# A change to a kernel

A Trainium2 kernel in raw Bass. Each change is traced through the code before it is run; then its result is given, and at the end why.

## The inputs

From the reference program:

~~~python
kernel_name = 'mk_cond_seq_d1_seqx_r4_0da689'
~~~

The reference program's inputs, by name, type and shape:

~~~text
x: float32 [16, 256, 256]
condB_t: float32 [16]
L0_cond_W1: float32 [128, 512]
L0_cond_b1: float32 [512]
L0_cond_W2: float32 [512, 512]
L0_cond_b2: float32 [512]
L0_cond_Wsc: float32 [512, 256]
L0_cond_bsc: float32 [256]
L0_cond_Wsh: float32 [512, 256]
L0_cond_bsh: float32 [256]
L0_cond_gamma: float32 [256, 256]
L0_cond_beta: float32 [256, 256]
L0_cond_W_in: float32 [256, 256]
L0_cond_b_in: float32 [256]
L0_cond_W_out: float32 [256, 256]
L0_cond_b_out: float32 [256]
~~~

## The kernel

This version passes the check below.

~~~python
from contextlib import ExitStack
import math
import numpy as np
import concourse.bass as bass
from concourse import mybir
F32 = mybir.dt.float32
BF16 = mybir.dt.bfloat16
ALU = mybir.AluOpType
ACT = mybir.ActivationFunctionType
AX = mybir.AxisListType
P = 128
B, S, D = 16, 256, 256
E = 128
H = 4 * E
C = D // P
KH = H // P
BP = 2
NP = B // BP
EPS = 1e-5
assert C == 2
GROUPS = ((0, 1), (1, 2), (2, 3), (3, 5), (5, 7), (7, NP))
CHAIN_OF_STEP = {0: 2, 1: 3, 3: 4, 5: 5}
N_WARM = 12
POOL_ONLY = (4, 6)
PRODUCTS = ["Y0", "Y1"] + [f"{layer}{p + 2 if layer == 'Y' else p}" for p in range(NP - 2) for layer in "YO"] + [f"O{NP - 2}", f"O{NP - 1}"]
ACCUMULATORS = 3
WARM_AFTER = 4
WARM_BETWEEN = 2
TURN_1 = 6.25
TURN_2 = 17.0 / 512.0
TURN_3 = 2.0 * math.pi - TURN_1 - TURN_2
ROUND = 1.5 * 2.0 ** 23
PI_BELOW = 3.1415925
COL_B1, COL_B2, COL_BSC, COL_BSH, COL_BIN, COL_BOUT = 0, KH, 2 * KH, 2 * KH + C, 2 * KH + 2 * C, 2 * KH + 3 * C
N_BIAS = 2 * KH + 4 * C
COL_FREQ, COL_TURNS, COL_PHASE = 0, 1, 2
def build(nc, x, t, w1, w2, wsc, wsh, biases, gamma, beta, w_in, w_out, enc, out):
    with ExitStack() as ctx:
        def sb(name, shape, dt=F32):
            return ctx.enter_context(nc.sbuf_tensor(name, shape, dt))
        def sem(name):
            return ctx.enter_context(nc.semaphore(name))
        x_sb = sb("x_sb", [P, NP, C, BP, S])
        act1 = sb("act1", [P, NP, C, BP, S])
        act2 = sb("act2", [P, NP, C, BP, S])
        o_sb = sb("o_sb", [P, NP, C, BP, S])
        squares = sb("squares", [P, S], BF16)
        w1_sb = sb("w1_sb", [P, H])
        w2_sb = sb("w2_sb", [P, KH, H])
        wss_sb = sb("wss_sb", [P, KH, 2, D])
        win_sb = sb("win_sb", [P, C, D])
        wout_sb = sb("wout_sb", [P, C, D])
        gamma_sb = sb("gamma_sb", [P, C, S])
        beta_sb = sb("beta_sb", [P, C, S])
        bias_sb = sb("bias_sb", [P, N_BIAS])
        enc_sb = sb("enc_sb", [P, 3])
        t_sb = sb("t_sb", [P, B])
        mean_w = sb("mean_w", [P, P])
        wsum = sb("wsum", [P, C])
        wmean = sb("wmean", [P, C])
        minus_half = sb("minus_half", [P, B])
        zeros = sb("zeros", [P, 512], BF16)
        angle = sb("angle", [P, B])
        turns = sb("turns", [P, B])
        h0 = sb("h0", [P, B])
        h1 = sb("h1", [P, KH, B])
        h2 = sb("h2", [P, KH, B])
        cond = sb("cond", [P, 2, C, B])
        mean_b = sb("mean_b", [P, 1])
        b_in_c = sb("b_in_c", [P, C])
        bn = sb("bn", [P, B, 6])
        part = sb("part", [P, B, 2])
        dev = sb("dev", [P, B])
        dev2 = sb("dev2", [P, B])
        neg_m1 = sb("neg_m1", [P, B])
        var1 = sb("var1", [P, B])
        rstd1 = sb("rstd1", [P, B])
        rowsum = sb("rowsum", [P, NP, C, BP])
        shift2 = sb("shift2", [P, NP, C, BP])
        wrow = sb("wrow", [P, NP, C, BP])
        wrow_sum = sb("wrow_sum", [P, NP, BP])
        sumsq = sb("sumsq", [P, NP, C, BP])
        sumsq_sum = sb("sumsq_sum", [P, NP, BP])
        var2 = sb("var2", [P, NP, BP])
        rstd2 = sb("rstd2", [P, NP, BP])
        big = [ctx.enter_context(nc.psum_tensor(f"big{i}", [P, C, BP * S], F32)) for i in range(ACCUMULATORS)]
        stat1 = ctx.enter_context(nc.psum_tensor("stat1", [P, 512], F32))
        stat2 = ctx.enter_context(nc.psum_tensor("stat2", [P, 512], F32))
        t_in, enc_in, w1_in, bias_in, w2_in = sem("t_in"), sem("enc_in"), sem("w1_in"), sem("bias_in"), sem("w2_in")
        wsc_in, wsh_in, win_in, wout_in = sem("wsc_in"), sem("wsh_in"), sem("win_in"), sem("wout_in")
        gamma_in, beta_in = sem("gamma_in"), sem("beta_in")
        x_in = [sem(f"x_in{p}") for p in range(NP)]
        out_done = sem("out_done")
        enc_step = sem("enc_step")
        zeros_set, consts_set = sem("zeros_set"), sem("consts_set")
        h0_ready, h1_mm, h1_ready = sem("h0_ready"), sem("h1_mm"), sem("h1_ready")
        h2_mm, h2_ready, cond_mm, cond_ready = sem("h2_mm"), sem("h2_ready"), sem("cond_mm"), sem("cond_ready")
        wsum_ready, wmean_ready = sem("wsum_ready"), sem("wmean_ready")
        mean_b_mm, mean_b_ready, b_in_c_ready = sem("mean_b_mm"), sem("mean_b_ready"), sem("b_in_c_ready")
        bn_done, part_ready = sem("bn_done"), sem("part_ready")
        mean1_mm, dev_ready, dev2_ready = sem("mean1_mm"), sem("dev_ready"), sem("dev2_ready")
        negm1_ready, var1_mm, var1_ready = sem("negm1_ready"), sem("var1_mm"), sem("var1_ready")
        rstd1_ready, centred, scaled, z1_ready = sem("rstd1_ready"), sem("centred"), sem("scaled"), sem("z1_ready")
        scaled_first, z1_first_ready = sem("scaled_first"), sem("z1_first_ready")
        act1_ready, mean2_mm, y_mm = sem("act1_ready"), sem("mean2_mm"), sem("y_mm")
        wrow_ready, wrow_sum_ready, sumsq_sum_ready = sem("wrow_ready"), sem("wrow_sum_ready"), sem("sumsq_sum_ready")
        shift2_ready, squared, var2_mm, var2_ready = sem("shift2_ready"), sem("squared"), sem("var2_mm"), sem("var2_ready")
        rstd2_ready, weighted, z2_ready, act2_ready = sem("rstd2_ready"), sem("weighted"), sem("z2_ready"), sem("act2_ready")
        o_mm, o_ready = sem("o_mm"), sem("o_ready")
        def bias_col(col, k=0):
            return bias_sb[:, col + k:col + k + 1]
        def pool_batches(p):
            return range(BP) if p in POOL_ONLY else range(1, BP)
        def pool_count(p):
            return sum(len(pool_batches(q)) for q in range(p))
        def dve_count(p):
            return BP * p - pool_count(p)
        def y_slot(p):
            return big[PRODUCTS.index(f"Y{p}") % ACCUMULATORS]
        def o_slot(p):
            return big[PRODUCTS.index(f"O{p}") % ACCUMULATORS]
        def wait_accumulator(pe, name):
            n = PRODUCTS.index(name)
            if n >= ACCUMULATORS:
                last = PRODUCTS[n - ACCUMULATORS]
                q = int(last[1:])
                if last[0] == "Y":
                    pe.wait_ge(weighted, C * BP * (q + 1))
                else:
                    pe.wait_ge(o_ready, C * (q + 1))
        block = ctx.enter_context(nc.Block())
        @block.sync
        def _(sp):
            def load_x(p):
                sp.dma_start(x_sb[:, p], x[p]).then_inc(x_in[p], 16)
            sp.dma_start(t_sb[:], t.rearrange("(a b) -> a b", a=1).to_broadcast([P, B])).then_inc(t_in, 16)
            sp.dma_start(enc_sb[:], enc).then_inc(enc_in, 16)
            sp.dma_start(bias_sb[:], biases).then_inc(bias_in, 16)
            sp.dma_start(w1_sb[:], w1).then_inc(w1_in, 16)
            sp.dma_start(w2_sb[:], w2.rearrange("(k p) n -> p k n", p=P)).then_inc(w2_in, 16)
            load_x(0)
            sp.dma_start(wss_sb[:, :, 0, :], wsc.rearrange("(k p) n -> p k n", p=P)).then_inc(wsc_in, 16)
            sp.dma_start(wss_sb[:, :, 1, :], wsh.rearrange("(k p) n -> p k n", p=P)).then_inc(wsh_in, 16)
            load_x(1)
            sp.dma_start(gamma_sb[:], gamma).then_inc(gamma_in, 16)
            sp.dma_start(beta_sb[:], beta).then_inc(beta_in, 16)
            sp.dma_start(win_sb[:], w_in.rearrange("(k p) n -> p k n", p=P)).then_inc(win_in, 16)
            load_x(2)
            load_x(3)
            sp.dma_start(wout_sb[:], w_out.rearrange("(k p) n -> p k n", p=P)).then_inc(wout_in, 16)
            for p in range(4, NP):
                load_x(p)
            for p in range(NP):
                for c in range(C):
                    sp.wait_ge(o_ready, C * p + c + 1)
                    sp.dma_start(out[p, :, c], o_sb[:, p, c]).then_inc(out_done, 16)
            sp.wait_ge(out_done, 16 * C * NP)
        @block.gpsimd
        def _(pool):
            nc.gpsimd.memset(minus_half[:], -0.5)
            nc.gpsimd.memset(mean_w[:], 1.0 / P).then_inc(consts_set, 1)
            pool.wait_ge(consts_set, 1)
            def layer1_rstd(g):
                lo, hi = BP * GROUPS[g][0], BP * GROUPS[g][1]
                pool.wait_ge(var1_ready, g + 1)
                nc.gpsimd.tensor_tensor(rstd1[:, lo:hi], var1[:, lo:hi], minus_half[:, lo:hi], ALU.pow).then_inc(rstd1_ready, 1)
            def layer1_input(p):
                if p == 0:
                    pool.wait_ge(gamma_in, 16)
                    pool.wait_ge(beta_in, 16)
                for n, b in enumerate(pool_batches(p)):
                    pool.wait_ge(centred, pool_count(p) + n + 1)
                    nc.gpsimd.tensor_tensor(act1[:, p, :, b], act1[:, p, :, b], gamma_sb[:], ALU.mult).then_inc(scaled, 1)
                for n, b in enumerate(pool_batches(p)):
                    pool.wait_ge(scaled, pool_count(p) + n + 1)
                    nc.gpsimd.tensor_tensor(act1[:, p, :, b], act1[:, p, :, b], beta_sb[:], ALU.add).then_inc(z1_ready, 1)
            def layer2_rstd(p):
                pool.wait_ge(var2_ready, p + 1)
                nc.gpsimd.tensor_tensor(rstd2[:, p], var2[:, p], minus_half[:, 0:BP], ALU.pow).then_inc(rstd2_ready, 1)
            for p in range(3):
                layer1_rstd(p)
                layer1_input(p)
            layer1_rstd(3)
            for p in range(NP):
                if CHAIN_OF_STEP.get(p + 1, 0) > 3:
                    layer1_rstd(CHAIN_OF_STEP[p + 1])
                layer2_rstd(p)
                if p + 3 < NP:
                    layer1_input(p + 3)
        @block.scalar
        def _(act):
            nc.scalar.preload_act_table_set("silu_and_others")
            act.wait_ge(enc_step, 8)
            nc.scalar.activation(h0[:], angle[:], ACT.Sin).then_inc(h0_ready, 1)
            act.wait_ge(h1_mm, 1)
            act.wait_ge(bias_in, 16)
            for k in range(KH):
                nc.scalar.activation(h1[:, k], big[0][:, 0, k * B:(k + 1) * B], ACT.Silu,
                                     bias=bias_col(COL_B1, k)).then_inc(h1_ready, 1)
            def modulated_silu(buf, p, b, c, **kw):
                i = BP * p + b
                return nc.scalar.activation(buf[:, c, b], buf[:, c, b], ACT.Silu, bias=cond[:, 1, c, i:i + 1],
                                            scale=cond[:, 0, c, i:i + 1], **kw)
            def activate1(p):
                act.wait_ge(z1_ready, pool_count(p + 1))
                act.wait_ge(z1_first_ready, dve_count(p + 1))
                for c in range(C):
                    for b in range(BP):
                        modulated_silu(act1[:, p], p, b, c,
                                       accum_out=rowsum[:, p, c, b:b + 1]).then_inc(act1_ready, 1)
            def square2(p):
                act.wait_ge(shift2_ready, p + 1)
                for c in range(C):
                    act.wait_ge(y_mm, C * p + c + 1)
                    for b in range(BP):
                        if C * BP * p + BP * c + b:
                            act.wait_ge(squared, C * BP * p + BP * c + b)
                        nc.scalar.activation(squares[:], y_slot(p)[:, c, b * S:(b + 1) * S], ACT.Square,
                                             bias=shift2[:, p, c, b:b + 1],
                                             accum_out=sumsq[:, p, c, b:b + 1]).then_inc(squared, 1)
            def activate2(p):
                for b in range(BP):
                    act.wait_ge(z2_ready, BP * p + b + 1)
                    for c in range(C):
                        modulated_silu(act2[:, p], p, b, c).then_inc(act2_ready, 1)
            act.wait_ge(cond_ready, 1)
            activate1(0)
            activate1(1)
            for p in range(NP):
                square2(p)
                if p > 0:
                    activate2(p - 1)
                if p + 2 < NP:
                    activate1(p + 2)
            activate2(NP - 1)
        @block.vector
        def _(dve):
            nc.vector.memset(zeros[:], 0.0).then_inc(zeros_set, 1)
            dve.wait_ge(t_in, 16)
            dve.wait_ge(enc_in, 16)
            nc.vector.tensor_scalar(angle[:], t_sb[:], 5000.0, enc_sb[:, COL_FREQ:COL_FREQ + 1],
                                    ALU.mult, ALU.mult).then_inc(enc_step, 1)
            dve.wait_ge(enc_step, 1)
            nc.vector.tensor_scalar(turns[:], angle[:], 1.0 / (2.0 * math.pi), enc_sb[:, COL_TURNS:COL_TURNS + 1],
                                    ALU.mult, ALU.add).then_inc(enc_step, 1)
            dve.wait_ge(enc_step, 2)
            nc.vector.tensor_scalar(turns[:], turns[:], ROUND, -ROUND, ALU.add, ALU.add).then_inc(enc_step, 1)
            for n, part_of_turn in enumerate((TURN_1, TURN_2, TURN_3)):
                dve.wait_ge(enc_step, 3 + n)
                nc.vector.scalar_tensor_tensor(angle[:], turns[:], -part_of_turn, angle[:],
                                               ALU.mult, ALU.add).then_inc(enc_step, 1)
            dve.wait_ge(enc_step, 6)
            nc.vector.tensor_scalar(angle[:], angle[:], enc_sb[:, COL_PHASE:COL_PHASE + 1], PI_BELOW,
                                    ALU.add, ALU.min).then_inc(enc_step, 1)
            dve.wait_ge(enc_step, 7)
            nc.vector.tensor_scalar(angle[:], angle[:], -PI_BELOW, None, ALU.max).then_inc(enc_step, 1)
            def stats1(p):
                dve.wait_ge(x_in[p], 16)
                for b in range(BP * p, BP * (p + 1)):
                    nc.vector.bn_stats(bn[:, b], x_sb[:, p, :, b % BP]).then_inc(bn_done, 1)
                for b in range(BP * p, BP * (p + 1)):
                    dve.wait_ge(bn_done, b + 1)
                    nc.vector.bn_aggr(part[:, b], bn[:, b]).then_inc(part_ready, 1)
            def stats1_deviation(g):
                lo, hi = BP * GROUPS[g][0], BP * GROUPS[g][1]
                dve.wait_ge(mean1_mm, g + 1)
                nc.vector.tensor_tensor(dev[:, lo:hi], part[:, lo:hi, 0], stat1[:, lo:hi], ALU.subtract).then_inc(dev_ready, 1)
                nc.vector.tensor_scalar(neg_m1[:, lo:hi], stat1[:, lo:hi], -1.0, None, ALU.mult).then_inc(negm1_ready, 1)
                dve.wait_ge(dev_ready, g + 1)
                nc.vector.tensor_tensor(dev2[:, lo:hi], dev[:, lo:hi], dev[:, lo:hi], ALU.mult).then_inc(dev2_ready, 1)
            def stats1_variance(g):
                lo, hi = BP * GROUPS[g][0], BP * GROUPS[g][1]
                dve.wait_ge(var1_mm, g + 1)
                nc.vector.tensor_scalar(var1[:, lo:hi], stat1[:, lo:hi], EPS, None, ALU.add).then_inc(var1_ready, 1)
            def group_of(p):
                return next(n for n, (lo, hi) in enumerate(GROUPS) if lo <= p < hi)
            def centre1(p):
                dve.wait_ge(rstd1_ready, group_of(p) + 1)
                dve.wait_ge(negm1_ready, group_of(p) + 1)
                for b in pool_batches(p):
                    i = BP * p + b
                    nc.vector.tensor_scalar(act1[:, p, :, b], x_sb[:, p, :, b], neg_m1[:, i:i + 1], rstd1[:, i:i + 1],
                                            ALU.add, ALU.mult).then_inc(centred, 1)
            def weigh_first(p):
                if p == 0:
                    dve.wait_ge(gamma_in, 16)
                    dve.wait_ge(beta_in, 16)
                dve.wait_ge(negm1_ready, group_of(p) + 1)
                nc.vector.scalar_tensor_tensor(act1[:, p, :, 0], x_sb[:, p, :, 0], neg_m1[:, BP * p:BP * p + 1], gamma_sb[:],
                                               ALU.add, ALU.mult).then_inc(scaled_first, 1)
                dve.wait_ge(rstd1_ready, group_of(p) + 1)
                dve.wait_ge(scaled_first, dve_count(p + 1))
                nc.vector.scalar_tensor_tensor(act1[:, p, :, 0], act1[:, p, :, 0], rstd1[:, BP * p:BP * p + 1], beta_sb[:],
                                               ALU.mult, ALU.add).then_inc(z1_first_ready, 1)
            def mean2_partial(p):
                dve.wait_ge(act1_ready, C * BP * (p + 1))
                nc.vector.tensor_tensor(wrow[:, p], rowsum[:, p], wmean[:].unsqueeze(2).to_broadcast([P, C, BP]),
                                        ALU.mult).then_inc(wrow_ready, 1)
                dve.wait_ge(wrow_ready, p + 1)
                nc.vector.tensor_tensor(wrow_sum[:, p], wrow[:, p, 0], wrow[:, p, 1], ALU.add).then_inc(wrow_sum_ready, 1)
            def mean_shift2(p):
                dve.wait_ge(mean2_mm, p + 1)
                nc.vector.tensor_tensor(shift2[:, p], b_in_c[:].unsqueeze(2).to_broadcast([P, C, BP]),
                                        stat2[:, 0:BP].unsqueeze(1).to_broadcast([P, C, BP]),
                                        ALU.subtract).then_inc(shift2_ready, 1)
            def variance2(p):
                dve.wait_ge(var2_mm, p + 1)
                nc.vector.tensor_scalar(var2[:, p], stat2[:, 0:BP], float(P) / (S * D), EPS,
                                        ALU.mult, ALU.add).then_inc(var2_ready, 1)
            def sum_squares2(p):
                dve.wait_ge(squared, C * BP * (p + 1))
                nc.vector.tensor_tensor(sumsq_sum[:, p], sumsq[:, p, 0], sumsq[:, p, 1], ALU.add).then_inc(sumsq_sum_ready, 1)
            def weight2(p):
                for c in range(C):
                    for b in range(BP):
                        nc.vector.scalar_tensor_tensor(act2[:, p, c, b], y_slot(p)[:, c, b * S:(b + 1) * S],
                                                       shift2[:, p, c, b:b + 1], gamma_sb[:, c],
                                                       ALU.add, ALU.mult).then_inc(weighted, 1)
            def normalise2(p):
                dve.wait_ge(rstd2_ready, p + 1)
                dve.wait_ge(weighted, C * BP * (p + 1))
                for b in range(BP):
                    nc.vector.scalar_tensor_tensor(act2[:, p, :, b], act2[:, p, :, b], rstd2[:, p, b:b + 1],
                                                   beta_sb[:], ALU.mult, ALU.add).then_inc(z2_ready, 1)
            def finish(p):
                for c in range(C):
                    dve.wait_ge(o_mm, C * p + c + 1)
                    nc.vector.scalar_tensor_tensor(o_sb[:, p, c].rearrange("q b s -> q (b s)"), o_slot(p)[:, c],
                                                   bias_col(COL_BOUT, c),
                                                   x_sb[:, p, c].rearrange("q b s -> q (b s)"),
                                                   ALU.add, ALU.add).then_inc(o_ready, 1)
            stats1(0)
            stats1_deviation(0)
            stats1_variance(0)
            dve.wait_ge(bias_in, 16)
            dve.wait_ge(h2_mm, 1)
            nc.vector.tensor_tensor(h2[:], big[1][:, 0, 0:KH * B].rearrange("p (k b) -> p k b", k=KH),
                                    bias_sb[:, COL_B2:COL_B2 + KH].unsqueeze(2).to_broadcast([P, KH, B]),
                                    ALU.add).then_inc(h2_ready, 1)
            centre1(0)
            stats1(1)
            weigh_first(0)
            stats1_deviation(1)
            dve.wait_ge(mean_b_mm, 1)
            nc.vector.tensor_scalar(mean_b[:], stat2[:, 0:1], 1.0 / C, None, ALU.mult).then_inc(mean_b_ready, 1)
            dve.wait_ge(win_in, 16)
            nc.vector.tensor_reduce(wsum[:], win_sb[:], AX.X, ALU.add).then_inc(wsum_ready, 1)
            dve.wait_ge(mean_b_ready, 1)
            nc.vector.tensor_scalar(b_in_c[:], bias_sb[:, COL_BIN:COL_BIN + C], mean_b[:, 0:1], None,
                                    ALU.subtract).then_inc(b_in_c_ready, 1)
            dve.wait_ge(wsum_ready, 1)
            nc.vector.tensor_scalar(wmean[:], wsum[:], float(P) / (S * D), None, ALU.mult).then_inc(wmean_ready, 1)
            stats1(2)
            stats1_variance(1)
            dve.wait_ge(cond_mm, 1)
            nc.vector.tensor_tensor(cond[:].rearrange("p a c b -> p (a c) b"),
                                    big[2][:, 0, 0:2 * C * B].rearrange("p (k b) -> p k b", k=2 * C),
                                    bias_sb[:, COL_BSC:COL_BSC + 2 * C].unsqueeze(2).to_broadcast([P, 2 * C, B]),
                                    ALU.add).then_inc(cond_ready, 1)
            stats1_deviation(2)
            centre1(1)
            weigh_first(1)
            dve.wait_ge(wmean_ready, 1)
            dve.wait_ge(b_in_c_ready, 1)
            mean2_partial(0)
            stats1(3)
            stats1_variance(2)
            mean_shift2(0)
            stats1(4)
            centre1(2)
            mean2_partial(1)
            weigh_first(2)
            mean_shift2(1)
            stats1_deviation(3)
            sum_squares2(0)
            stats1(5)
            weight2(0)
            stats1_variance(3)
            variance2(0)
            mean2_partial(2)
            centre1(3)
            normalise2(0)
            mean_shift2(2)
            sum_squares2(1)
            weigh_first(3)
            weight2(1)
            centre1(4)
            variance2(1)
            mean2_partial(3)
            stats1(6)
            normalise2(1)
            mean_shift2(3)
            stats1_deviation(4)
            sum_squares2(2)
            weight2(2)
            stats1_variance(4)
            variance2(2)
            finish(0)
            stats1(7)
            mean2_partial(4)
            centre1(5)
            weigh_first(5)
            normalise2(2)
            sum_squares2(3)
            weight2(3)
            for p in range(4, NP):
                mean_shift2(p)
                if CHAIN_OF_STEP.get(p):
                    stats1_deviation(CHAIN_OF_STEP[p])
                finish(p - 3)
                if CHAIN_OF_STEP.get(p):
                    stats1_variance(CHAIN_OF_STEP[p])
                variance2(p - 1)
                if p + 2 < NP:
                    centre1(p + 2)
                    if p + 2 not in POOL_ONLY:
                        weigh_first(p + 2)
                if p + 1 < NP:
                    mean2_partial(p + 1)
                normalise2(p - 1)
                sum_squares2(p)
                weight2(p)
            variance2(NP - 1)
            finish(NP - 3)
            normalise2(NP - 1)
            finish(NP - 2)
            finish(NP - 1)
        @block.tensor
        def _(pe):
            def warm(n):
                for _ in range(n):
                    nc.tensor.matmul(big[2][:, 1], zeros[:, 0:P], zeros[:], start=True, stop=True)
            def mean1(g):
                lo, hi = BP * GROUPS[g][0], BP * GROUPS[g][1]
                if g > 0:
                    pe.wait_ge(var1_ready, g)
                pe.wait_ge(part_ready, hi)
                nc.tensor.matmul(stat1[:, lo:hi], mean_w[:], part[:, lo:hi, 0], start=True, stop=True).then_inc(mean1_mm, 1)
            def variance1(g):
                lo, hi = BP * GROUPS[g][0], BP * GROUPS[g][1]
                pe.wait_ge(negm1_ready, g + 1)
                pe.wait_ge(dev2_ready, g + 1)
                nc.tensor.matmul(stat1[:, lo:hi], mean_w[:], part[:, lo:hi, 1], start=True, stop=False)
                nc.tensor.matmul(stat1[:, lo:hi], mean_w[:], dev2[:, lo:hi], start=False, stop=True).then_inc(var1_mm, 1)
            def product(acc, w, act_in, c, chunk_wait=None):
                for k in range(C):
                    if chunk_wait is not None:
                        chunk_wait(k)
                    mm = nc.tensor.matmul(acc[:, c], w[:, k, c * P:(c + 1) * P],
                                          act_in[:, k].rearrange("p b s -> p (b s)"),
                                          start=(k == 0), stop=(k == C - 1))
                return mm
            def mean2(p):
                pe.wait_ge(wrow_sum_ready, p + 1)
                if p == 0:
                    pe.wait_ge(mean_b_ready, 1)
                elif p == 1:
                    pe.wait_ge(shift2_ready, 1)
                else:
                    pe.wait_ge(var2_ready, p - 1)
                nc.tensor.matmul(stat2[:, 0:BP], mean_w[:], wrow_sum[:, p], start=True, stop=True).then_inc(mean2_mm, 1)
            def variance2(p):
                if p < NP - 1:
                    pe.wait_ge(shift2_ready, p + 2)
                else:
                    pe.wait_ge(var2_ready, p)
                pe.wait_ge(sumsq_sum_ready, p + 1)
                nc.tensor.matmul(stat2[:, 0:BP], mean_w[:], sumsq_sum[:, p], start=True, stop=True).then_inc(var2_mm, 1)
            def layer2(p, c):
                if c == 0:
                    wait_accumulator(pe, f"O{p}")
                    pe.wait_ge(act2_ready, C * BP * (p + 1))
                    if p == 0:
                        pe.wait_ge(wout_in, 16)
                product(o_slot(p), wout_sb, act2[:, p], c).then_inc(o_mm, 1)
            pe.wait_ge(zeros_set, 1)
            warm(N_WARM)
            pe.wait_ge(h0_ready, 1)
            pe.wait_ge(w1_in, 16)
            for n in range(KH):
                mm = nc.tensor.matmul(big[0][:, 0, n * B:(n + 1) * B], w1_sb[:, n * P:(n + 1) * P], h0[:], start=True, stop=True)
            mm.then_inc(h1_mm, 1)
            warm(4)
            pe.wait_ge(h1_ready, KH)
            pe.wait_ge(w2_in, 16)
            pe.wait_ge(consts_set, 1)
            for n in range(KH):
                for k in range(KH):
                    mm = nc.tensor.matmul(big[1][:, 0, n * B:(n + 1) * B], w2_sb[:, k, n * P:(n + 1) * P], h1[:, k],
                                          start=(k == 0), stop=(k == KH - 1))
                warm(WARM_BETWEEN)
                if n == 1:
                    mean1(0)
                if n == 2:
                    variance1(0)
            mm.then_inc(h2_mm, 1)
            pe.wait_ge(bias_in, 16)
            for c in range(C):
                mm = nc.tensor.matmul(stat2[:, 0:1], mean_w[:], bias_col(COL_BIN, c), start=(c == 0), stop=(c == C - 1))
            mm.then_inc(mean_b_mm, 1)
            warm(2)
            pe.wait_ge(h2_ready, 1)
            pe.wait_ge(wsc_in, 16)
            pe.wait_ge(wsh_in, 16)
            for n in range(2 * C):
                for k in range(KH):
                    mm = nc.tensor.matmul(big[2][:, 0, n * B:(n + 1) * B], wss_sb[:, k, n // C, (n % C) * P:(n % C + 1) * P],
                                          h2[:, k], start=(k == 0), stop=(k == KH - 1))
                if n < 2 * C - 1:
                    warm(WARM_BETWEEN)
                if n == 1:
                    mean1(1)
                if n == 2:
                    variance1(1)
            mm.then_inc(cond_mm, 1)
            warm(WARM_AFTER)
            pe.wait_ge(win_in, 16)
            mean1(2)
            pe.wait_ge(cond_ready, 1)
            for p in range(NP):
                wait_accumulator(pe, f"Y{p}")
                product(y_slot(p), win_sb, act1[:, p], 0,
                        lambda k: pe.wait_ge(act1_ready, C * BP * p + BP * (k + 1))).then_inc(y_mm, 1)
                if p == 0:
                    variance1(2)
                elif CHAIN_OF_STEP.get(p):
                    mean1(CHAIN_OF_STEP[p])
                mean2(p)
                product(y_slot(p), win_sb, act1[:, p], 1).then_inc(y_mm, 1)
                if p > 0 and CHAIN_OF_STEP.get(p):
                    variance1(CHAIN_OF_STEP[p])
                if p > 0:
                    variance2(p - 1)
                if p >= 2:
                    layer2(p - 2, 0)
                    if p == NP - 1:
                        variance2(p)
                    layer2(p - 2, 1)
            for p in range(NP - 2, NP):
                layer2(p, 0)
                layer2(p, 1)
def kernel(x, condB_t, L0_cond_W1, L0_cond_b1, L0_cond_W2, L0_cond_b2, L0_cond_Wsc, L0_cond_bsc, L0_cond_Wsh,
           L0_cond_bsh, L0_cond_gamma, L0_cond_beta, L0_cond_W_in, L0_cond_b_in, L0_cond_W_out, L0_cond_b_out):
    import concourse.bacc as bacc
    from concourse.bass_utils import run_bass_kernel_spmd
    def cols(a):
        return np.asarray(a).reshape(-1, P).T
    def features_first(a):
        return np.ascontiguousarray(np.asarray(a).T.reshape(C, P, S).transpose(1, 0, 2))
    half = E // 2
    freqs = np.exp(np.arange(half, dtype=np.float32) * np.float32(-math.log(10000.0) / (half - 1)))
    enc = np.zeros((P, 3), np.float32)
    enc[:, COL_FREQ] = np.tile(freqs, 2)
    enc[half:, COL_TURNS] = 0.25
    enc[half:, COL_PHASE] = math.pi / 2
    arrays = {
        "x": np.ascontiguousarray(np.asarray(x).reshape(NP, BP, S, C, P).transpose(0, 4, 3, 1, 2)),
        "t": np.ascontiguousarray(condB_t),
        "w1": np.ascontiguousarray(L0_cond_W1),
        "w2": np.ascontiguousarray(L0_cond_W2),
        "wsc": np.ascontiguousarray(L0_cond_Wsc),
        "wsh": np.ascontiguousarray(L0_cond_Wsh),
        "biases": np.ascontiguousarray(np.concatenate(
            [cols(a) for a in (L0_cond_b1, L0_cond_b2, L0_cond_bsc, L0_cond_bsh, L0_cond_b_in, L0_cond_b_out)], axis=1)),
        "gamma": features_first(L0_cond_gamma),
        "beta": features_first(L0_cond_beta),
        "w_in": np.ascontiguousarray(L0_cond_W_in),
        "w_out": np.ascontiguousarray(L0_cond_W_out),
        "enc": enc,
    }
    nc = bacc.Bacc("TRN2", target_bir_lowering=False, num_devices=1)
    args = {n: nc.dram_tensor(f"{n}_dram", a.shape, mybir.dt.from_np(a.dtype), kind="ExternalInput").ap()
            for n, a in arrays.items()}
    out = nc.dram_tensor("out_dram", (NP, P, C, BP, S), F32, kind="ExternalOutput").ap()
    build(nc, out=out, **args)
    r = run_bass_kernel_spmd(nc, [{f"{n}_dram": a for n, a in arrays.items()}], core_ids=[0])
    got = r.results[0]["out_dram"]
    return np.ascontiguousarray(got.transpose(0, 3, 4, 2, 1)).reshape(B, S, D)
~~~

## The check

Each version is built for the chip and then run in the instruction-level simulator with its race detector on. The run must end, and the outputs must be finite and agree with the reference within bounds. A version can fail by a data race, a semaphore race, a deadlock, NaN or inf, wrong values, a read of memory that it has not written, or a refusal by the build. The simulator fills memory that was never written with NaN and refuses most reads of bytes that still belong to an earlier tile. The race detector takes semaphore waits and drains, with what follows from them, as order. Queue order serves between TensorE's matmuls and transposes, except in the row-tile case below; on another engine it does not order a compute instruction's write after an earlier compute instruction's read, whatever the distance. It also counts as data races, when nothing orders them, two engines on one PSUM bank and 32-partition quadrant, reads included; two matmuls from different row tiles of one tiling mode into one bank and quadrant; and two Pool instructions in which different Q7 cores both read or both write the same 16 partitions, the cores being counted from each operand's start partition. A wait on an engine's compute instruction covers its earlier compute instructions. Most reads of SBUF or PSUM bytes last written under another tensor's name are refused, padding included.

## Change 1, to the kernel above

~~~diff
--- before.py
+++ after.py
@@ -20,8 +20,8 @@
 assert C == 2
 GROUPS = ((0, 1), (1, 2), (2, 3), (3, 5), (5, 7), (7, NP))
 CHAIN_OF_STEP = {0: 2, 1: 3, 3: 4, 5: 5}
-N_WARM = 12
-POOL_ONLY = (4, 6)
+N_WARM = 11
+POOL_ONLY = (4, 5)
 PRODUCTS = ["Y0", "Y1"] + [f"{layer}{p + 2 if layer == 'Y' else p}" for p in range(NP - 2) for layer in "YO"] + [f"O{NP - 2}", f"O{NP - 1}"]
 ACCUMULATORS = 3
 WARM_AFTER = 4
@@ -128,6 +128,8 @@
                     pe.wait_ge(weighted, C * BP * (q + 1))
                 else:
                     pe.wait_ge(o_ready, C * (q + 1))
+        pieces = [(p, c, b, n) for p in range(NP) for c in range(C)
+                  for b, n in (((0, BP),) if (p, c) != (NP - 1, C - 1) else tuple((b, 1) for b in range(BP)))]
         block = ctx.enter_context(nc.Block())
         @block.sync
         def _(sp):
@@ -150,11 +152,10 @@
             sp.dma_start(wout_sb[:], w_out.rearrange("(k p) n -> p k n", p=P)).then_inc(wout_in, 16)
             for p in range(4, NP):
                 load_x(p)
-            for p in range(NP):
-                for c in range(C):
-                    sp.wait_ge(o_ready, C * p + c + 1)
-                    sp.dma_start(out[p, :, c], o_sb[:, p, c]).then_inc(out_done, 16)
-            sp.wait_ge(out_done, 16 * C * NP)
+            for n_done, (p, c, b, n) in enumerate(pieces):
+                sp.wait_ge(o_ready, n_done + 1)
+                sp.dma_start(out[p, :, c, b:b + n], o_sb[:, p, c, b:b + n]).then_inc(out_done, 16)
+            sp.wait_ge(out_done, 16 * len(pieces))
         @block.gpsimd
         def _(pool):
             nc.gpsimd.memset(minus_half[:], -0.5)
@@ -180,11 +181,12 @@
             for p in range(3):
                 layer1_rstd(p)
                 layer1_input(p)
-            layer1_rstd(3)
             for p in range(NP):
                 if CHAIN_OF_STEP.get(p + 1, 0) > 3:
                     layer1_rstd(CHAIN_OF_STEP[p + 1])
                 layer2_rstd(p)
+                if p == 0:
+                    layer1_rstd(3)
                 if p + 3 < NP:
                     layer1_input(p + 3)
         @block.scalar
@@ -323,12 +325,13 @@
                     nc.vector.scalar_tensor_tensor(act2[:, p, :, b], act2[:, p, :, b], rstd2[:, p, b:b + 1],
                                                    beta_sb[:], ALU.mult, ALU.add).then_inc(z2_ready, 1)
             def finish(p):
-                for c in range(C):
-                    dve.wait_ge(o_mm, C * p + c + 1)
-                    nc.vector.scalar_tensor_tensor(o_sb[:, p, c].rearrange("q b s -> q (b s)"), o_slot(p)[:, c],
-                                                   bias_col(COL_BOUT, c),
-                                                   x_sb[:, p, c].rearrange("q b s -> q (b s)"),
-                                                   ALU.add, ALU.add).then_inc(o_ready, 1)
+                for n_done, (q, c, b, n) in enumerate(pieces):
+                    if q == p:
+                        dve.wait_ge(o_mm, n_done + 1)
+                        nc.vector.scalar_tensor_tensor(o_sb[:, p, c, b:b + n].rearrange("q b s -> q (b s)"),
+                                                       o_slot(p)[:, c, b * S:(b + n) * S], bias_col(COL_BOUT, c),
+                                                       x_sb[:, p, c, b:b + n].rearrange("q b s -> q (b s)"),
+                                                       ALU.add, ALU.add).then_inc(o_ready, 1)
             stats1(0)
             stats1_deviation(0)
             stats1_variance(0)
@@ -378,8 +381,8 @@
             stats1_variance(3)
             variance2(0)
             mean2_partial(2)
+            normalise2(0)
             centre1(3)
-            normalise2(0)
             mean_shift2(2)
             sum_squares2(1)
             weigh_first(3)
@@ -399,12 +402,13 @@
             stats1(7)
             mean2_partial(4)
             centre1(5)
-            weigh_first(5)
+            sum_squares2(3)
             normalise2(2)
-            sum_squares2(3)
+            mean_shift2(4)
             weight2(3)
             for p in range(4, NP):
-                mean_shift2(p)
+                if p > 4:
+                    mean_shift2(p)
                 if CHAIN_OF_STEP.get(p):
                     stats1_deviation(CHAIN_OF_STEP[p])
                 finish(p - 3)
@@ -417,12 +421,16 @@
                         weigh_first(p + 2)
                 if p + 1 < NP:
                     mean2_partial(p + 1)
-                normalise2(p - 1)
-                sum_squares2(p)
+                if p < NP - 1:
+                    normalise2(p - 1)
+                    sum_squares2(p)
+                else:
+                    sum_squares2(p)
+                    normalise2(p - 1)
+                    variance2(p)
                 weight2(p)
-            variance2(NP - 1)
+            normalise2(NP - 1)
             finish(NP - 3)
-            normalise2(NP - 1)
             finish(NP - 2)
             finish(NP - 1)
         @block.tensor
@@ -442,12 +450,13 @@
                 pe.wait_ge(dev2_ready, g + 1)
                 nc.tensor.matmul(stat1[:, lo:hi], mean_w[:], part[:, lo:hi, 1], start=True, stop=False)
                 nc.tensor.matmul(stat1[:, lo:hi], mean_w[:], dev2[:, lo:hi], start=False, stop=True).then_inc(var1_mm, 1)
-            def product(acc, w, act_in, c, chunk_wait=None):
+            def product(acc, w, act_in, c, chunk_wait=None, batches=(0, BP)):
+                b, n = batches
                 for k in range(C):
                     if chunk_wait is not None:
                         chunk_wait(k)
-                    mm = nc.tensor.matmul(acc[:, c], w[:, k, c * P:(c + 1) * P],
-                                          act_in[:, k].rearrange("p b s -> p (b s)"),
+                    mm = nc.tensor.matmul(acc[:, c, b * S:(b + n) * S], w[:, k, c * P:(c + 1) * P],
+                                          act_in[:, k, b:b + n].rearrange("p b s -> p (b s)"),
                                           start=(k == 0), stop=(k == C - 1))
                 return mm
             def mean2(p):
@@ -472,7 +481,9 @@
                     pe.wait_ge(act2_ready, C * BP * (p + 1))
                     if p == 0:
                         pe.wait_ge(wout_in, 16)
-                product(o_slot(p), wout_sb, act2[:, p], c).then_inc(o_mm, 1)
+                for q, c_piece, b, n in pieces:
+                    if (q, c_piece) == (p, c):
+                        product(o_slot(p), wout_sb, act2[:, p], c, batches=(b, n)).then_inc(o_mm, 1)
             pe.wait_ge(zeros_set, 1)
             warm(N_WARM)
             pe.wait_ge(h0_ready, 1)
~~~

### Trace

1. The hunks in order.
- a. `N_WARM` 12 to 11; `POOL_ONLY` becomes (4, 5), which shifts the counts on `centred`, `scaled`, `z1_ready`, `scaled_first`, `z1_first_ready`.
- b. New list `pieces`: 15 entries (p, c, 0, 2), then (7, 1, 0, 1) and (7, 1, 1, 1); 17 in all.
- c. SP stores go by piece: `o_ready`, `out_done`, `o_sb`, `out`.
- d. Pool: `layer1_rstd(3)` moves behind `layer2_rstd(0)`; `rstd1_ready`, `rstd2_ready`.
- e. DVE `finish` goes by piece: `o_mm`, `o_slot(p)`, `o_sb`, `o_ready`.
- f. DVE: `normalise2(0)` before `centre1(3)`.
- g. DVE: `weigh_first(5)` removed, `sum_squares2(3)` before `normalise2(2)`, `mean_shift2(4)` before `weight2(3)`; `stat2`, `shift2`.
- h. DVE tail: for p = 7, `sum_squares2(7)`, `normalise2(6)`, `variance2(7)`, `weight2(7)`, then `normalise2(7)` before `finish(5)`.
- i. PE `product` takes a batch range and writes `acc[:, c, b*S:(b+n)*S]`.
- j. PE `layer2` runs one product per piece, each raising `o_mm`.

2. Counts under `POOL_ONLY = (4, 5)`. Pool batches per pair: 1, 1, 1, 1, 2, 2, 1, 1. `pool_count(p)` for p = 0..8 is 0, 1, 2, 3, 4, 6, 8, 9, 10, and `dve_count(p)` is 0, 1, 2, 3, 4, 4, 4, 5, 6. `weigh_first` runs for 0, 1, 2, 3, then in the loop for 6 (p = 4) and 7 (p = 5): six calls. `weigh_first(6)` is the fifth and waits `scaled_first` at `dve_count(7)` = 5; `weigh_first(7)` waits 6. `centre1(5)` now covers both batches and brings `centred` to 8, and `layer1_input(5)` waits 7 and 8. `activate1(6)` waits `z1_ready` 9 and `z1_first_ready` 5. Every batch of `act1` has one writer, and the counts agree.

3. Pool order, hunks d and f. Pool now runs `layer2_rstd(0)`, `layer1_rstd(3)`, `layer1_input(3)`. The first waits `var2_ready` 1, the second `var1_ready` 4. DVE issues `stats1_variance(3)` and then `variance2(0)`, both ahead of `normalise2(0)` (waits `rstd2_ready` 1) and `centre1(3)` (waits `rstd1_ready` 4). Does `variance2(0)` depend on the delayed `rstd1` of group 3? It needs PE `variance2(0)`, which waits `shift2_ready` 2 and `sumsq_sum_ready` 1, both raised earlier in the DVE list from pairs 0 and 1. `rstd1_ready` still climbs in group order 0..5, so no cycle forms here.

4. Hunk g. `mean_shift2(4)` waits `mean2_mm` 5. PE step p = 4 waits on the accumulator of Y4. `PRODUCTS` is Y0, Y1, Y2, O0, Y3, O1, Y4, O2, Y5, O3, Y6, O4, Y7, O5, O6, O7, so Y4 has index 6 and follows O0: `pe.wait_ge(o_ready, 2)`, met by `finish(0)` earlier in the list. `mean2(4)` waits `wrow_sum_ready` 5 (`mean2_partial(4)`) and `var2_ready` 3 (`variance2(2)`), both issued before. PE step 3 ends in `layer2(1)`, which waits `weighted` 12 from `weight2(2)`, also earlier. `weight2(3)` is not on that path. The next PE write to `stat2`, `variance2(3)`, waits `shift2_ready` 5, so the read stays guarded.

5. `sum_squares2(3)` moved up waits `squared` 16. ACT runs `square2(2)`, `activate2(1)`, `activate1(4)`, `square2(3)`; none of these needs `normalise2(2)`. `weight2(3)` reads the Y3 banks after that wait, so ACT and DVE do not meet there. It reads `shift2[:, 3]` behind the same wait, since `square2(3)` waited `shift2_ready` 4.

6. Tail, hunk h. DVE at p = 7: `mean_shift2(7)`, `finish(4)`, `variance2(6)`, `sum_squares2(7)`, `normalise2(6)`, `variance2(7)`. `sum_squares2(7)` waits `squared` 32. ACT reaches `square2(7)` after `activate2(5)`, fed by `normalise2(5)` at p = 6. `variance2(7)` waits `var2_mm` 8. PE step 7 runs `variance2(6)`, `layer2(5, 0)`, `variance2(7)`. O5 has index 13 and follows Y6: `weighted` 28, from `weight2(6)`. PE `variance2(7)` waits `var2_ready` 7 and `sumsq_sum_ready` 8, both raised just before. `normalise2(7)` waits `rstd2_ready` 8 and `weighted` 32, which follow. O6 waits `o_ready` 10 (`finish(4)`) and O7 waits `weighted` 32. The tail runs to its end.

7. Piece numbering. For p < 7, piece (p, c) has `n_done = 2p + c`, the old count, so `pe.wait_ge(o_ready, C * (q + 1))` holds for every q it is used with (at most 4). `o_mm` and `o_ready` end at 17 and `out_done` at 272 = 16 × 17. The two last stores `out[7, :, 1, b:b + 1]` name disjoint DRAM rows of 256 floats, each behind its own `o_ready` value 16 or 17. Only DVE raises `o_ready` and only PE raises `o_mm`, so each wait has one meeting increment.

8. The split accumulation. O7 has index 15, so `o_slot(7)` is `big[0]`, of shape [128, 2, 512] fp32: 2 KiB per c, one bank each. Piece 15 writes columns 0:256 of `big[0][:, 1]` with `start=True` at k = 0 and accumulates at k = 1. Piece 16 writes columns 256:512 the same way. Does the second `start=True` spoil the first result? The Trainium skill, "PSUM — Partial Sum Buffer", states that a first matmul clears the written-bits of the whole bank but not the data, and that matmuls complete in program order. Piece 15's group is complete by then, so its values stand. The moving operand `act_in[:, k, b:b + n]` is 256 contiguous floats.

9. The reader of the split bank. In `finish(7)`, piece 15 executes `dve.wait_ge(o_mm, n_done + 1)` with value 16 and then reads `o_slot(p)[:, c, b * S:(b + n) * S]`, columns 0:256 of `big[0][:, 1]` on all 128 partitions. `o_mm` reaches 16 at the end of piece 15's second matmul. What holds back piece 16's matmuls? In `layer2(7, 1)` the waits sit under `if c == 0:`, and the loop `for q, c_piece, b, n in pieces:` calls `product` with `chunk_wait=None`. PE therefore issues the two matmuls into columns 256:512 at once, with no wait on `o_ready` 16. DVE's read waits for 16, not 17, so it is not ordered after those matmuls either. `finish(5)`, `finish(6)` and piece 14 wait `o_mm` at most 15 and add nothing.

10. The columns are disjoint, but the bank and all four quadrants are shared. The same PSUM page states that two engines on one bank and quadrant collide even at different addresses, and the check counts this as a data race. The unsplit pieces escape it because c = 0 and c = 1 are separate banks; the split of (7, 1) puts a TensorE write and a VectorE read in one bank with no semaphore in either direction.

11. Weighing. The recounted semaphores, the Pool reorder and the DVE reorders close without a cycle or an unguarded access. The values are unaffected by the split. One fault remains, and the missing order is present on every schedule: the DVE read of piece 15 against the PE writes of piece 16 in the bank of `big[0][:, 1]`. The version should fail near its end with a PSUM bank conflict reported as a data race.

Verdict before the run: it fails with a data race (chance of passing: 4 in 100).

### Result

The version failed with a data race.

~~~text
PsumBankConflict: PSUM bank conflict (core 0): DVE READ(big0) and the earlier PE WRITE(big0) both use PSUM bank 1, partitions 0-31, and nothing orders them: the earlier instruction is PE instruction #173 and engine DVE is only synchronized with PE instructions through #171.
Prior Instruction I-1024 :  PE Matmult out=[dt.float32@big0_set+768:[[1024, 128], [1, 256]]] in=[dt.float32@act2_set+7936:[[8192, 128], [1, 256]], dt.float32@wout_sb_set+384:[[512, 128], [1, 128]]] start_tensor_calc=False stop_tensor_calc=True tile_size=(128, 128) tile_position=(0, 0)  update:S[o_mm]++1
Current Instruction I-742 : DVE TensorScalarPtr wait:S[o_mm]>=16 out=[dt.float32@o_sb_set+7680:[[8192, 128], [1, 256]]] in=[dt.float32@big0_set+512:[[1024, 128], [1, 256]], dt.float32@bias_sb_set+15:[[16, 128], [1, 1]], dt.float32@x_sb_set+7680:[[8192, 128], [1, 256]]] op0=AluOpType.add reverse0=False op1=AluOpType.add reverse1=False apply_transpose=False is_tensor_scalar_addr=False is_scalar_tensor_tensor=True is_tensor_tensor_scan=False negate_second_output=False  update:S[o_ready]++1
~~~

## Trying a fix

Steps 9 and 10 found this. PE #173 is piece 16's last matmul, at `big0_set+768`; DVE reads `big0_set+512` after `o_mm` 16, synchronized only through #171. The read must wait for every piece of its bank, which keeps the split products and stores.

~~~diff
--- before.py
+++ after.py
@@ -328,5 +328,5 @@
                 for n_done, (q, c, b, n) in enumerate(pieces):
                     if q == p:
-                        dve.wait_ge(o_mm, n_done + 1)
+                        dve.wait_ge(o_mm, sum(piece[:2] <= (q, c) for piece in pieces))
                         nc.vector.scalar_tensor_tensor(o_sb[:, p, c, b:b + n].rearrange("q b s -> q (b s)"),
                                                        o_slot(p)[:, c, b * S:(b + n) * S], bias_col(COL_BOUT, c),
~~~

The count is 2p + c + 1 for unsplit pieces, as before, and 17 for both pieces of (7, 1), so both reads follow the last PE write to that bank. PE has no wait between those pieces, so no cycle arises, and `o_mm` ends at 17. The stores still wait `o_ready` 16 and 17. A second fault hidden behind the first is possible in the last read and stores, which look ordered. Chance of passing: 95 in 100.

The patched version passed the check.

The run confirms that waiting for 17 on `o_mm` orders both reads of the split bank after PE's last write there; the patched version was not run on a chip. The patch cures the fault and keeps both split stores. It gives up the overlap of piece 15's read with piece 16's matmuls. A PE wait on `o_ready` 16 before those matmuls would be another place to mend (not run). The recounts and reorders were not tested alone.

## Why change 1 failed

The case turns on ordering by PSUM bank and quadrant, not by column; the check counts an unordered pair of engines there as a race. Before the change, each `o_mm` increment covered a whole bank, so no later matmul of the same product could meet the read.

The Trainium skill, "PSUM — Partial Sum Buffer", states that such an overlap raises a collision error and mostly gives the reader wrong data, so on a chip the output could be wrong when the two overlap (not run).

The trace in hindsight. Step 9 decided it, with step 10's bank and quadrant rule, and both hold. Step 2 is wrong to say that every batch of `act1` has one writer: DVE centres a Pool batch, Pool scales and shifts it, and ACT activates it in place, each behind a semaphore. What holds is that each batch takes one path to its input, through Pool or through `weigh_first`. The trace named no second fault, and none showed. The patched version keeps the recounts and reorders of steps 2 to 7 unchanged, which agrees with those closures in the simulator.

To carry over. When a matmul output is split into column pieces with a semaphore increment each, check whether the reader of one piece shares a PSUM bank and quadrant with the matmuls of the next. Disjoint columns do not separate them; a different bank, a different quadrant or a wait in either direction does.
